# A change to a kernel

A Trainium2 kernel in Tile for eight cores. Each change is traced through the code before it is run; then its result is given, and at the end why.

## The inputs

From the reference program:

~~~python
kernel_name = 'mk_macaron_d1_jaxref_r8_ea3fe9'
_drawn_inputs = setup_float32
def setup_float32(seed: int=0):
    np.random.seed(seed)
    _w = jnp.asarray
    def _L0_attn_setup():
        import jax, jax.numpy as jnp
        import numpy as np
        import math
        WINDOW = 64
        N_HEAD = 16
        key = jax.random.key(0)
        ks = jax.random.split(key, 5)
        B, L, D = (2, 512, 128)
        s = 0.02
        return {'x': jax.random.normal(ks[0], (B, L, D), dtype=jnp.float32), 'Wq': jax.random.normal(ks[1], (D, D), dtype=jnp.float32) * s, 'bq': jnp.zeros((D,), jnp.float32), 'Wk': jax.random.normal(ks[2], (D, D), dtype=jnp.float32) * s, 'bk': jnp.zeros((D,), jnp.float32), 'Wv': jax.random.normal(ks[3], (D, D), dtype=jnp.float32) * s, 'bv': jnp.zeros((D,), jnp.float32), 'Wo': jax.random.normal(ks[4], (D, D), dtype=jnp.float32) * s, 'bo': jnp.zeros((D,), jnp.float32)}
    _L0_attn_in = _L0_attn_setup()
    def _L0_ffn_setup():
        import jax, jax.numpy as jnp
        import numpy as np
        B, L, D = (2, 128, 128)
        HID, E, K = (256, 8, 2)
        key = jax.random.key(0)
        ks = jax.random.split(key, 4)
        std = 0.02
        return {'x': jax.random.normal(ks[0], (B, L, D), dtype=jnp.float32), 'router_scale': jnp.ones((D,), dtype=jnp.float32), 'router_w': jax.random.normal(ks[1], (D, E), dtype=jnp.float32) * std, 'gating_w': jax.random.normal(ks[2], (E, 2, HID, D), dtype=jnp.float32) * std, 'linear_w': jax.random.normal(ks[3], (E, HID, D), dtype=jnp.float32) * std, 'per_expert_scale': jnp.ones((E,), dtype=jnp.float32)}
    _L0_ffn_in = _L0_ffn_setup()
    _d = {'L0_attn_x': _L0_attn_in['x'], 'L0_attn_Wq': _L0_attn_in['Wq'], 'L0_attn_bq': _L0_attn_in['bq'], 'L0_attn_Wk': _L0_attn_in['Wk'], 'L0_attn_bk': _L0_attn_in['bk'], 'L0_attn_Wv': _L0_attn_in['Wv'], 'L0_attn_bv': _L0_attn_in['bv'], 'L0_attn_Wo': _L0_attn_in['Wo'], 'L0_attn_bo': _L0_attn_in['bo'], 'L0_ffn_router_scale': _L0_ffn_in['router_scale'], 'L0_ffn_router_w': _L0_ffn_in['router_w'], 'L0_ffn_gating_w': _L0_ffn_in['gating_w'], 'L0_ffn_linear_w': _L0_ffn_in['linear_w'], 'L0_ffn_per_expert_scale': _L0_ffn_in['per_expert_scale']}
    _x0 = _d['L0_attn_x']
    _d['L0_attn_x'] = jax.random.normal(jax.random.fold_in(jax.random.key(0), 1), (16, 256, 128), dtype=_x0.dtype)
    del _x0
    return _d
def setup_float32(seed=0):
    import zlib
    import numpy as np
    out = dict(_drawn_inputs(seed))
    spreads = {'L0_attn_bq': (0.0, 0.8),
     'L0_attn_bk': (0.0, 0.8),
     'L0_attn_bv': (0.0, 0.381),
     'L0_attn_bo': (0.0, 0.1),
     'L0_ffn_router_scale': (1.0, 0.6),
     'L0_ffn_per_expert_scale': (1.0, 0.6)}
    factors = {'L0_attn_Wq': 8.0,
     'L0_attn_Wk': 8.0,
     'L0_attn_Wv': 8.0,
     'L0_ffn_router_w': 8.0,
     'L0_ffn_gating_w': 8.0,
     'L0_ffn_linear_w': 8.0}
    for name, (base, spread) in spreads.items():
        noise = np.random.default_rng([zlib.crc32(name.encode()), seed]).standard_normal(out[name].shape)
        drawn = base * np.exp(spread * noise) if base else spread * noise
        out[name] = jnp.asarray(drawn.astype(out[name].dtype))
    for name, factor in factors.items():
        out[name] = (out[name] * factor).astype(out[name].dtype)
    return out
def setup_inputs():
    return {k: jnp.asarray(v).astype(jnp.bfloat16) for k, v in setup_float32(0).items()}
~~~

## The kernel

This version passes the check below. Parts that the changes do not touch are left out, as marked.

~~~python
import math
import concourse.bass as bass
from concourse import mybir
from concourse.masks import make_identity
F32 = mybir.dt.float32
F32R = mybir.dt.float32r
F16 = mybir.dt.float16
BF16 = mybir.dt.bfloat16
ACT = mybir.ActivationFunctionType
OP = mybir.AluOpType
AX = mybir.AxisListType
NB = 2
TT = 2
D = 128
E = 8
H = 16
DH = 8
HID = 256
def input_shard_spec():
    return {"L0_attn_x": (("core_a", "core_b", "hbm"), None, None)}
def kernel(tc, ins, outs):
    nc = tc.nc
    with (
        tc.sbuf_pool(name="const", bufs=1) as cp,
        tc.sbuf_pool(name="work", bufs=2) as wp,
        tc.psum_pool(name="pg", bufs=2) as pg,
        tc.psum_pool(name="pm", bufs=2) as pm,
        tc.psum_pool(name="p1", bufs=1) as p1,
        tc.tile_pool(name="dram", bufs=1, space=bass.MemoryType.DRAM) as dp,
    ):
        Kernel(tc, nc, ins, outs, cp, wp, pg, pm, p1, dp).run()
ORDER = """
vo0 s32 mj mask vo1 st23 one selm st24 pw23 wr wt0 pw24 xn23 wa0 sh3 xn24 ~14 pt23 pes wt1 wd0 hi3 lo3
pt24 wa1 sh4 wd1 ~2 pl3 hi4 G0.0 lg3 lo4 z3 G0.1 mp3 ge0.0 ng0 H0.0 ng2 ge0.1 ng1 G0.3 th3 a10.0 G0.2
ge0.3 c3 H0.3 ge0.2 pc3 a10.3 H0.2 L2 wt2 cT3 a10.2 H0.1 W0 L0 wa2 wd2 pl4 L1 wt3 a10.1 L3 G0.4 D0.0 wa3
lg4 wd3 A0 G0.5 mp4 ge0.4 z4 H0.4 ge0.5 G0.6 th4 a10.4 H0.5 ge0.6 c4 H0.6 am0.1 D0.1 am0.0 G0.7 a10.5 D0.2
l0.0 ge0.7 am0.2 G1.2 D0.3 am0.4 l0.1 am0.3 ge1.2 H0.7 a10.6 l0.2 am0.5 A1 a10.7 l0.3 A2 H1.2 am0.7 am0.6
l0.4 pc4 a11.2 l0.5 G1.3 cT4 A3 l0.6 W1 ge1.3 H1.3 l0.7 a11.3 G1.1 D1.0 yT0 G1.4 ge1.1 py0 ge1.4 H1.4 st10
x10 H1.1 a11.4 G1.7 pw10 D1.1 G1.0 a11.1 ge1.7 H1.7 xn10 am1.3 D1.2 ge1.0 H1.0 am1.2 D1.3 pt10 a11.0 G1.6
am1.1 xa0 A4 a11.7 pq0 ge1.6 G1.5 am1.4 q0 am1.0 H1.6 k0 qe0 ge1.5 H1.5 a11.6 A5 kd0 X0 am1.7 l1.0 S0.0.1
a11.5 l1.1 pv0 mx0.0.3 am1.5 l1.2 va0 S0.1.0 mx0.0.2 l1.3 mx0.1.0 ~2 S0.1.1 am1.6 l1.4 mx0.1.1 ~3 l1.5
mx0.1.2 S0.0.0 vd0 A6 l1.6 mx0.1.3 ~3 l1.7 mx0.0.0 pm0.1 yT1 mT0.1 mx0.0.1 py1 P0.1.0 x11 st11 pm0.0
P0.1.1 ex0.1.0 pw11 mT0.0 ex0.1.1 xn11 ex0.1.3 ~13 pt11 P0.0.0 xa1 ex0.1.2 pq1 py2 ex0.0.0 po0.1 st12 q1
k1 P0.0.1 ex0.0.1 qe1 kd1 pw12 ro0.1 pv1 x12 ex0.0.2 S1.0.1 xn12 ex0.0.3 mx1.0.2 ~7 pt12 va1 ~2 S1.0.0
mx1.0.3 xa2 vd1 pot0.1 pq2 po0.0 oT0.1 mx1.0.0 q2 k2 pv2 qe2 ro0.0 va2 ~6 S2.1.1 mx1.0.1 ~2 pot0.0 oT0.0
mx2.1.3 ~8 pm1.0 pwo0.0 mT1.0 mx2.1.2 S2.1.0 pwo0.1 mx2.1.1 ~1 P1.0.0 mx2.1.0 ex1.0.1 x20 ~10 pm2.1
ex1.0.0 P1.0.1 st20 mT2.1 ex1.0.3 ~3 P2.1.0 pw20 ex1.0.2 ex2.1.0 sh0 xn20 ~9 P2.1.1 ex2.1.1 pt20 ex2.1.2
po1.0 xf0 ex2.1.3 ro1.0 ~4 pl0 Y0 lg0 hi0 ~7 po2.1 z0 mp0 pot1.0 J0.4 ro2.1 J0.7 th0 oT1.0 gl0.4 c0 ~9
pot2.1 pwo1.0 oT2.1 C0.0 gl0.7 x21 J0.1 pwo2.1 cs0.0 st21 J0.0 gl0.1 x22 C0.1 pw21 xs0.0 gl0.0 st22 ~3
J0.6 sh1 K0.0 cs0.1 K0.1 xn21 gl0.6 J0.3 a20.0 pt21 C0.3 kc0.1 xs0.1 J0.2 pw22 xf1 n0.0 xs0.3 gl0.3 K0.3
a20.1 pl1 gl0.2 hi1 K0.2 a20.3 C0.2 J1.0 cs0.2 a20.2 J1.1 sh2 K0.7 gl1.0 n0.1 lg1 xs0.2 K0.6 kc0.7 z1 n0.2
mp1 xn22 J0.5 th1 a20.6 K0.4 gl1.1 a20.7 n0.3 gl0.5 c1 pt22 a20.4 K0.5 xf2 C1.0 a20.5 J1.3 cs1.0 pl2 n0.4
hi2 J1.2 gl1.3 lg2 xs1.0 n0.5 gl1.2 z2 C1.1 mp2 n0.6 th2 xs1.1 K1.0 n0.7 kc1.0 c2 J2.0 F0 K1.3 gl2.0 C2.0
a21.0 K1.1 kc1.3 xs2.0 J2.3 J2.1 gl2.3 a21.1 K1.2 a21.3 C2.1 gl2.1 n1.0 a21.2 K2.0 n1.1 xs2.1 kc2.0 K2.1
n1.2 a22.1 J2.2 a22.0 n1.3 gl2.2 K2.2 F1 K2.3 a22.2 ~3 n2.0 a22.3 ~3 n2.1 ~3 n2.2 ~3 n2.3 F2
"""
OTHER = """
am0.0 am0.2 am0.3 am0.7 am1.2 am1.4 xs0.0 xs0.1 xs0.2 a20.1 a20.7 xs1.0 a21.0 a21.3 a22.0
""".split()
class Node:
    def __init__(self, name, eng, dur, reads, writes, fn, ready=0.0):
        self.name, self.eng, self.dur, self.fn, self.ready = name, eng, dur, fn, ready
        self.reads, self.writes = reads, writes
class Unit:
    def __init__(self, b, ts):
        self.b, self.ts, self.n = b, ts, len(ts)
        self.N = 128 * self.n
        self.base = 256 * b + 128 * ts[0]
        self.per = 2 // self.n
    def blocks(self, s):
        return [(e, k) for e in range(s * self.per, (s + 1) * self.per) for k in range(2)]
    @property
    def steps(self):
        return range(E // self.per)
class Kernel:
    def __init__(self, tc, nc, ins, outs, cp, wp, pg, pm, p1, dp=None):
        self.tc, self.nc, self.ins, self.outs = tc, nc, ins, outs
        self.cp, self.wp, self.pg, self.pm, self.p1, self.dp = cp, wp, pg, pm, p1, dp
        self.batches = [Unit(0, [0, 1]), Unit(1, [0, 1])]
        self.units = [Unit(0, [0, 1]), Unit(1, [0]), Unit(1, [1])]
        self.t = {}
        self.sum = None
    def misc(self, shape, dt=F32, name="misc"):
        return self.pm.tile(shape, dt, name=name, tag="misc")
    def loads(self):
        nc, cp, ins = self.nc, self.cp, self.ins
        x = ins["L0_attn_x"]
        self.xb = cp.tile([128, NB * TT, D], BF16, name="xb")
        nc.sync.dma_start(out=self.xb[:], in_=x[:, :, :].rearrange("b (t p) d -> p (b t) d", p=128))
        self.rwb = cp.tile([128, E], BF16, name="rwb")
        nc.scalar.dma_start(out=self.rwb[:], in_=ins["L0_ffn_router_w"][:, :])
        self.rsb = cp.tile([128, 1], BF16, name="rsb")
        nc.scalar.dma_start(out=self.rsb[:], in_=ins["L0_ffn_router_scale"].rearrange("(d o) -> d o", o=1))
        self.pesb = cp.tile([128, E], BF16, name="pesb")
        nc.scalar.dma_start(
            out=self.pesb[:],
            in_=ins["L0_ffn_per_expert_scale"].rearrange("(o e) -> o e", o=1).to_broadcast([128, E]),
        )
        self.gwn = cp.tile([128, 4 * E, D], BF16, name="gwn")
        gsrc = ins["L0_ffn_gating_w"].rearrange("e g (k p) d -> p (e g k) d", p=128)
        for i in range(4):
            nc.sync.dma_start(out=self.gwn[:, 8 * i:8 * i + 8, :], in_=gsrc[:, 8 * i:8 * i + 8, :])
        self.linb = cp.tile([128, 2 * E, D], BF16, name="linb")
        nc.sync.dma_start(out=self.linb[:], in_=ins["L0_ffn_linear_w"].rearrange("e (k p) d -> p (e k) d", p=128))
        self.wan = cp.tile([128, 4, D], BF16, name="wan")
        for i, n in enumerate(("Wq", "Wk", "Wv", "Wo")):
            nc.sync.dma_start(out=self.wan[:, i, :], in_=ins["L0_attn_" + n][:, :])
    def consts(self):
        nc, cp, ins = self.nc, self.cp, self.ins
        zero = self.zero = cp.tile([128, 512], BF16, name="zero")
        nc.vector.memset(zero[:], 0.0)
        warm = self.p1.tile([128, 512], F32, name="warm", tag="y")
        for i in range(9):
            nc.tensor.matmul(warm[:], zero[:, 0:128], zero[:])
        nc.scalar.preload_act_table(ACT.Gelu_apprx_tanh)
        self.idf = cp.tile([128, 128], F32, name="idf")
        make_identity(nc, self.idf[:])
        self.nhalf = cp.tile([128, NB * TT], F32, name="nhalf")
        nc.gpsimd.memset(self.nhalf[:], -0.5)
        self.idb = cp.tile([128, 128], BF16, name="idb")
        nc.vector.tensor_copy(self.idb[:], self.idf[:])
        self.idh = cp.tile([128, 128], F16, name="idh")
        nc.vector.tensor_copy(self.idh[:], self.idf[:])
    def bias_loads(self):
        nc, cp, ins = self.nc, self.cp, self.ins
        self.bcb = cp.tile([128, 3], BF16, name="bcb")
        for i, n in enumerate(("bq", "bk", "bv")):
            nc.sync.dma_start(out=self.bcb[:, i:i + 1], in_=ins["L0_attn_" + n].rearrange("(d o) -> d o", o=1))
        self.bo = cp.tile([1, D], BF16, name="bo")
        nc.sync.dma_start(out=self.bo[:], in_=ins["L0_attn_bo"].rearrange("(o d) -> o d", o=1))
    def const_nodes(self, node):
        nc, cp = self.nc, self.cp
        @node("wr", "DVE", .8, (), ["wr"], ready=12.0)
        def _():
            wr = self.wr = cp.tile([128, E], F32, name="wr")
            rs32 = cp.tile([128, 1], F32, name="rs32")
            nc.vector.tensor_copy(rs32[:], self.rsb[:])
            nc.vector.tensor_scalar(wr[:], self.rwb[:], rs32[:], 1.0 / math.sqrt(D), OP.mult, OP.mult)
            self.whl = cp.tile([128, 2, E], BF16, name="whl")
            nc.vector.tensor_copy(self.whl[:, 0, :], wr[:])
            nc.vector.tensor_sub(self.whl[:, 1, :], wr[:], self.whl[:, 0, :])
        @node("pes", "DVE", .08, (), ["pes"], ready=14.6)
        def _():
            self.pesq = cp.tile([128, E], F32, name="pesq")
            nc.vector.tensor_scalar(self.pesq[:], self.pesb[:], 0.25, None, OP.mult)
        @node("mj", "DVE", .2, (), ["mj"])
        def _():
            self.mj = cp.tile([128, 4], F32, name="mj")
            nc.vector.tensor_reduce(
                self.mj[:], self.idf[:].rearrange("p (g j r) -> p j g r", j=4, r=8), AX.XY, OP.add)
        @node("mask", "DVE", .2, ["mj"], ["mask"])
        def _():
            self.maskj = cp.tile([128, 4, 64], F16, name="maskj")
            nc.vector.tensor_copy(self.maskj[:], self.mj[:].unsqueeze(2).to_broadcast([128, 4, 64]))
        @node("s32", "DVE", .09, (), ["s32"])
        def _():
            self.s32 = cp.tile([128, 4], F32, name="s32")
            nc.vector.tensor_reduce(
                self.s32[:], self.idf[:].rearrange("p (g i) -> p i g", i=32)[:, 0:4, :], AX.X, OP.add)
        @node("selm", "Pool", .55, ["s32"], ["selm"])
        def _():
            self.selm = cp.tile([128, 4, 128], BF16, name="selm")
            nc.gpsimd.tensor_copy(self.selm[:], self.s32[:].unsqueeze(2).to_broadcast([128, 4, 128]))
        @node("one", "Pool", .22, (), ["one"])
        def _():
            self.bone = cp.tile([128, 64], F16, name="bone")
            nc.gpsimd.memset(self.bone[:], 1.0 / 32)
            self.one = cp.tile([1, 128], BF16, name="one")
            nc.gpsimd.memset(self.one[:], 1.0)
        for b in range(NB):
            @node(f"vo{b}", "Pool", .67, (), [f"vo{b}"])
            def _(b=b):
                v = self.vaug[b] = cp.tile([128, 4, H, 9], F16, name=f"vaug{b}")
                nc.gpsimd.memset(v[:], 1.0)
                nc.gpsimd.memset(v[64:128, 3, :, :], 0.0)
        for iu, u in enumerate(self.units):
            @node(f"ng{iu}", "Pool", .15 * u.n, (), [f"ng{iu}"])
            def _(u=u):
                u.negm = cp.tile([128, u.n, 4, 32], BF16, name=f"negm{u.base}")
                nc.gpsimd.memset(u.negm[:], 0.0)
    def attn_weights(self):
        nc, cp = self.nc, self.cp
        self.wop = cp.tile([128, 2, 2, 8, 8], BF16, name="wop")
# ... lines 184 to 195 left out
        self.wqkv = cp.tile([128, 3, 128], F32R, name="wqkv")
        nc.scalar.copy(self.wqkv[:], pt[:, 0:3, :])
        self.waT = cp.tile([128, 3, 128], F16, name="waT")
        nc.scalar.copy(self.waT[:], pt[:, 3:6, :])
        yield
        self.bcol = cp.tile([128, 3], F32, name="bcol")
        nc.vector.tensor_copy(self.bcol[:], self.bcb[:])
        self.bqs = cp.tile([128, 1], F32, name="bqs")
        nc.vector.tensor_scalar(self.bqs[:], self.bcol[:, 0:1], 1.0 / math.sqrt(DH), None, OP.mult)
        bvb = cp.tile([128, 128], F16, name="bvb")
        nc.vector.tensor_copy(bvb[:], self.bcol[:, 2:3].to_broadcast([128, 128]))
        yield
        pb = self.misc([128, 128], name="pb")
        nc.tensor.matmul(pb[:], bvb[:], self.waT[:, 2, :], start=True, stop=False)
        nc.tensor.matmul(pb[:], self.one[:], self.bo[:], start=False, stop=True)
        yield
        bias = cp.tile([128, 128], F32, name="bias")
        nc.scalar.copy(bias[:], pb[:])
        yield
        self.brow = cp.tile([128, 128], F16, name="brow")
        nc.gpsimd.tensor_copy(self.brow[:], bias[:])
        for r in (slice(32, 64), slice(96, 128)):
            nc.gpsimd.tensor_sub(self.brow[r], bias[r], self.brow[r])
        yield
    def gate_weights(self, node, i):
        nc, t = self.nc, self.t
        @node(f"wt{i}", "PE", .45, [], [f"g{i % 2}:ptg{i}"], ready=12.95 + 1.46 * i)
        def _():
            pt = t["ptg", i] = self.pg.tile([128, 8, 128], BF16, name="ptg", tag=f"g{i % 2}")
            for j in range(8):
                nc.tensor.transpose(pt[:, j, :], self.gwn[:, 8 * i + j, :], self.idb[:])
        @node(f"wa{i}", "ACT", .48, [f"g{i % 2}:ptg{i}"], [f"w{i}a"])
        def _():
            nc.scalar.copy(self.gwT[:, 8 * i:8 * i + 4, :], t["ptg", i][:, 0:4, :])
        act = f"wd{i}" in OTHER
        @node(f"wd{i}", "ACT" if act else "DVE", .48 if act else .33, [f"g{i % 2}:ptg{i}"], [f"w{i}b"])
        def _():
            (nc.scalar.copy if act else nc.vector.tensor_copy)(
                self.gwT[:, 8 * i + 4:8 * i + 8, :], t["ptg", i][:, 4:8, :])
    def keep_warm(self, n):
        if self.sum is None and "warm" not in self.t:
            self.t["warm"] = self.p1.tile([128, 512], F32, name="warm", tag="y")
        ap = self.t["warm"][:] if self.sum is None else self.sum
        while n:
            k = min(n, ap.shape[1] // 128)
            n -= k
            self.nc.tensor.matmul(ap[:, 0:128 * k], self.zero[:, 0:128], self.zero[:, 0:128 * k], start=self.sum is None,
                                  stop=self.sum is None, skip_group_check=True)
    def lin_weights(self, i):
        self.nc.gpsimd.tensor_copy(self.lin[:, 4 * i:4 * i + 4, :], self.linb[:, 4 * i:4 * i + 4, :])
    def transposed(self, xn, T):
        pt = self.misc([128, T * 128], name="pt")
        for t in range(T):
            self.nc.tensor.transpose(pt[:, 128 * t:128 * t + 128], xn[:, t, :], self.idf[:])
        return pt
    def nodes(self):
        nc, wp, pg, p1, t = self.nc, self.wp, self.pg, self.p1, self.t
        out = []
        def node(name, eng, dur, reads=(), writes=(), ready=0.0):
            def add(fn):
                out.append(Node(name, eng, dur, list(reads), list(writes), fn, ready))
                return fn
            return add
        U = self.units
        self.vaug = [None] * NB
        self.const_nodes(node)
        for i in range(4):
            self.gate_weights(node, i)
        for i in range(4):
            node(f"L{i}", "Pool", .55, [], [f"lin{i}"], ready=20.4)(lambda i=i: self.lin_weights(i))
        for i, (eng, dur, rd, wr) in enumerate((
                ("Pool", .46, [], ["wop"]), ("PE", .42, ["wop"], ["misc:ptw"]), ("ACT", .74, ["misc:ptw"], ["waT"]),
                ("DVE", .45, [], ["bcol"]), ("PE", .2, ["waT", "bcol", "one"], ["misc:pb"]),
                ("ACT", .16, ["misc:pb"], ["bias"]), ("Pool", 1.0, ["bias"], ["brow"]))):
            node(f"A{i}", eng, dur, rd, wr, ready=22.0 if i == 3 else 21.0)(lambda: next(self.A))
        for b, u in enumerate(self.batches):
            iu = 3 + b
            self.route_nodes(node, iu, u)
            @node(f"W{b}", "SP", 2.1, [f"cT{iu}"], [f"cd{b}"])
            def _(iu=iu):
                t["cd", iu] = self.dp.tile([E, 256], F32, name=f"cd{iu}")
                nc.sync.dma_start(out=t["cd", iu][:], in_=t["cT", iu][:])
            for p in range(E // 2):
                @node(f"D{b}.{p}", "SP", 1.3 if p else 3.5, [f"cbs{b}.{p - 1}" if p else f"cd{b}"], [f"cbs{b}.{p}"])
                def _(iu=iu, p=p):
                    c = t["cbs", iu, p] = wp.tile([128, 2, 256], F32, name=f"cbs{iu}{p}", bufs=1)
                    nc.sync.dma_start(out=c[:], in_=t["cd", iu][2 * p:2 * p + 2, :].rearrange(
                        "(o e) n -> o e n", o=1).to_broadcast([128, 2, 256]))
        for b, u in enumerate(self.batches):
            self.ffn1_nodes(node, b, u)
        for iu, u in enumerate(U):
# ... lines 287 to 293 left out
    def ffn1_nodes(self, node, iu, u):
        nc, wp, pg, p1, t = self.nc, self.wp, self.pg, self.p1, self.t
        shape = [128, 1, 2, u.N]
        for s in u.steps:
# ... lines 298 to 300 left out
            def gate(i, bl=bl, k=k):
                g = t[f"g{i}", k] = pg.tile([128, 2, u.N], F32, name=f"g{i}")
                for x, (e, kk) in enumerate(bl):
                    for n, h in enumerate((t["hi", 3 + iu], t["lo", 3 + iu])):
                        nc.tensor.matmul(g[:, x, :], self.gwT[:, 4 * e + 2 * i + kk, :], h[:],
                                         start=(n == 0), stop=(n == 1))
            node(f"G{k}", "PE", .53, ws + [f"hi{3 + iu}", f"lo{3 + iu}"], [f"g0:{k}"])(lambda gate=gate: gate(0))
            node(f"H{k}", "PE", .53, ws + [f"hi{3 + iu}", f"lo{3 + iu}"], [f"g1:{k}"])(lambda gate=gate: gate(1))
            @node(f"ge{k}", "ACT", .48, [f"g0:{k}"], [f"h:{k}"])
            def _(k=k):
                t["h", k] = wp.tile([128, 2, u.N], F32, name="h0", bufs=4)
                nc.scalar.activation(t["h", k][:], t["g0", k][:], ACT.Gelu_apprx_tanh)
            @node(f"a1{k}", "DVE", .6, [f"g1:{k}", f"h:{k}"], [f"a1:{k}"])
            def _(k=k):
                t["a1", k] = wp.tile([128, 2, u.N], F32, name="a1", bufs=8)
                nc.vector.tensor_tensor(t["a1", k][:], t["g1", k][:], t["h", k][:], OP.mult)
            dve = f"am{k}" in OTHER
            @node(f"am{k}", "DVE" if dve else "Pool", .6 if dve else 1.22,
                  [f"a1:{k}", f"cbs{iu}.{s // 2}"], [f"a:{k}"])
            def _(k=k, s=s, dve=dve):
                a = t["a", k] = wp.tile(shape, F32R, name="a", bufs=8)
                c = t["cbs", 3 + iu, s // 2][:, s % 2:s % 2 + 1, :]
                (nc.vector if dve else nc.gpsimd).tensor_tensor(
                    a[:], t["a1", k][:].rearrange("p (e k) n -> p e k n", k=2),
                    c.unsqueeze(2).to_broadcast(shape), OP.mult)
            @node(f"l{k}", "PE", .27,
                  [f"a:{k}"] + sorted({f"lin{e // 2}" for e, _ in bl}) + ([f"y:{iu}"] if s else []), [f"y:{iu}"])
            def _(k=k, s=s, bl=bl):
                if s == 0:
                    t["y", iu] = p1.tile([128, u.N], F32, name="y")
                    t.pop("warm", None)
                self.sum = t["y", iu][:] if s < E - 1 else None
                for x, (e, kk) in enumerate(bl):
                    w, a = self.lin[:, 2 * e + kk, :], t["a", k][:].rearrange("p e k n -> p (e k) n")[:, x, :]
                    nc.tensor.matmul(t["y", iu][:], w, a, start=(e == 0 and kk == 0), stop=False, skip_group_check=True)
                if s == E - 1:
                    for x in range(u.n):
                        nc.tensor.matmul(t["y", iu][:, 128 * x:128 * x + 128], self.xb[:, u.base // 128 + x, :], self.idb[:],
                                         start=False, stop=True, skip_group_check=True)
        @node(f"yT{iu}", "ACT", .26, [f"y:{iu}"], [f"yT{iu}"])
        def _():
            t["yT", iu] = wp.tile([128, u.N], F32, name=f"yT{iu}", bufs=1)
            nc.scalar.copy(t["yT", iu][:], t["y", iu][:])
        for i, v in enumerate(self.units):
            if v.b != u.b:
                continue
            @node(f"py{i}", "PE", .14 * v.n, [f"yT{iu}"], [f"misc:py{i}"])
            def _(i=i, v=v):
                t["py", i] = self.misc([128, v.n, D], name="py")
                for x in range(v.n):
                    c = 128 * (v.ts[0] + x)
                    nc.tensor.transpose(t["py", i][:, x, :], t["yT", iu][:, c:c + 128], self.idf[:])
            @node(f"x1{i}", "ACT", .26 if v.n == 2 else .16, [f"misc:py{i}", f"ve1{i}"], [f"x1{i}"])
            def _(i=i, v=v):
                t["x1", i] = wp.tile([128, v.n, D], F32, name=f"x1{i}", bufs=1)
                nc.scalar.copy(t["x1", i][:], t["py", i][:])
    def source(self, key, iu):
        return self.xb[:, 2 * iu - 6:2 * iu - 4, :] if iu > 2 else self.t["py" if key == "1" else "x2", iu]
    def norm_nodes(self, node, iu, u, key):
# ... lines 360 to 364 left out
        def _():
            x = self.source(key, iu)
            st = wp.tile([128, u.n, 6], F32, name="st" + k, bufs=1)
            mv = t["mv", k] = wp.tile([128, u.n, 2], F32, name="mv" + k, bufs=1)
            for i in range(u.n):
                nc.vector.bn_stats(st[:, i, :], x[:, i, :])
            for i in range(u.n):
                nc.vector.bn_aggr(mv[:, i, :], st[:, i, :])
            t["ve", k] = wp.tile([128, u.n], F32, name="ve" + k, bufs=1)
            nc.vector.tensor_scalar(t["ve", k][:], mv[:, :, 1], 1e-5, None, OP.add)
        @node(f"pw{k}", "Pool", .66 if two else .5, [f"ve{k}"], [f"rs{k}"])
        def _():
            t["rs", k] = wp.tile([128, u.n], F32, name="rs" + k, bufs=1)
            nc.gpsimd.tensor_tensor(t["rs", k][:], t["ve", k][:], self.nhalf[:, 0:u.n], OP.pow)
        @node(f"xn{k}", "DVE", .26 * u.n, [f"rs{k}"] + src + ([f"x1{iu}"] if key == "1" else []), [f"xn{k}"])
        def _():
            x, mv, rs = self.source(key, iu), t["mv", k], t["rs", k]
            xn = t["xn", k] = wp.tile([128, u.n, D], F32, name="xn" + k, bufs=1)
            for i in range(u.n):
                nc.vector.tensor_scalar(
                    xn[:, i, :], x[:, i, :], mv[:, i, 0:1], rs[:, i:i + 1], OP.subtract, OP.mult)
        @node(f"pt{k}", "PE", .22 * u.n, [f"xn{k}"], [f"misc:pt{k}"])
        def _():
            t["pt", k] = self.transposed(t["xn", k], u.n)
    def attn_nodes(self, node, iu, u):
        nc, wp, pg, p1, t = self.nc, self.wp, self.pg, self.p1, self.t
        self.norm_nodes(node, iu, u, "1")
        two, t0, b = u.n == 2, u.ts[0], u.b
        @node(f"xa{iu}", "ACT", .26 if two else .16, [f"misc:pt1{iu}"], [f"xa{iu}"])
        def _():
            if ("xaT", b) not in t:
                t["xaT", b] = wp.tile([128, TT * 128], F32R, name=f"xaT{b}", bufs=1)
                t["kT", b] = wp.tile([128, 64 + TT * 128], F16, name=f"kT{b}", bufs=1)
            nc.scalar.copy(t["xaT", b][:, 128 * t0:128 * t0 + u.N], t["pt", f"1{iu}"][:])
        xcols = slice(128 * t0, 128 * t0 + u.N)
        @node(f"pq{iu}", "PE", .4 if two else .3, [f"xa{iu}", "waT"], [f"misc:pq{iu}"])
        def _():
            t["pq", iu] = self.misc([128, 2, u.N], name="pq")
            for i in range(2):
                nc.tensor.matmul(t["pq", iu][:, i, :], self.wqkv[:, i, :], t["xaT", b][:, xcols])
        @node(f"q{iu}", "ACT", .36 if two else .25, [f"misc:pq{iu}", "bcol"], [f"q{iu}"])
        def _():
            t["q", iu] = wp.tile([128, u.N], F16, name=f"q{iu}", bufs=1)
            nc.scalar.activation(t["q", iu][:], t["pq", iu][:, 0, :], ACT.Identity, bias=self.bqs[:],
                                 scale=1.0 / math.sqrt(DH))
        @node(f"qe{iu}", "DVE", .6 if two else .33, [f"q{iu}", "mask"], [f"qe{iu}"])
        def _():
            qe = t["qe", iu] = wp.tile([128, 2 * u.n, 4, 64], F16, name=f"qe{iu}", bufs=1)
            shape = [128, 2 * u.n, 4, 64]
            nc.vector.tensor_tensor(
                qe[:], t["q", iu][:].rearrange("p (c n) -> p c n", n=64).unsqueeze(2).to_broadcast(shape),
                self.maskj[:].unsqueeze(1).to_broadcast(shape), OP.mult)
        @node(f"k{iu}", "ACT", .36 if two else .25, [f"misc:pq{iu}", "bcol"], [f"k{iu}"])
        def _():
            nc.scalar.activation(t["kT", b][:, 64 + 128 * t0:64 + 128 * t0 + u.N], t["pq", iu][:, 1, :],
                                 ACT.Identity, bias=self.bcol[:, 1:2])
# ... lines 421 to 429 left out
        def _():
            pv = t["pv", iu] = self.misc([128, w1 - w0, 128], name="pv")
            for w in range(w0, w1):
                nc.tensor.matmul(pv[:, w - w0, :], t["xaT", b][:, 64 * w:64 * w + 128], self.wqkv[:, 2, :])
        @node(f"va{iu}", "ACT", .16 + .1 * (w1 - w0 - 1), [f"misc:pv{iu}", f"vo{b}"], [f"va{iu}"])
        def _():
            nc.scalar.copy(va()[:, w0:w1, :, 0:8], t["pv", iu][:].rearrange("p w (h r) -> p w h r", r=8))
# ... lines 437 to 443 left out
        def keys(c, g):
            return t["kT", b][32 * g:32 * g + 32, 64 * c:64 * c + 128]
        def queries(c, g, j, n):
            return t["qe", iu][32 * g:32 * g + 32, c - 2 * t0, j:j + n, :].rearrange("p j q -> p (j q)")
        for tt in u.ts:
            for h in range(2):
                ks = [f"{iu}.{tt}.{g}" for g in (2 * h, 2 * h + 1)]
                @node(f"S{iu}.{tt}.{h}", "PE", .36, [f"qe{iu}"] + t[f"kdeps{iu}"], [f"g{1 - h}:S{k}" for k in ks])
                def _(tt=tt, h=h, ks=ks):
                    for k in ks:
                        t["S", k] = pg.tile([128, 2, 2, 128], F32, name="s", tag=f"g{1 - h}")
                    for c2 in range(2):
                        for jj in range(2):
                            for i, k in enumerate(ks):
                                g, c = 2 * h + i, 2 * tt + c2
                                nc.tensor.matmul(t["S", k][:, c2, jj, :], queries(c, g, 2 * jj, 2), keys(c, g))
                for i, k in enumerate(ks):
                    @node(f"mx{k}", "DVE", .6, [f"g{1 - h}:S{k}", f"ng{iu}"], [f"mx{k}"])
                    def _(tt=tt, g=2 * h + i, k=k):
                        nc.vector.tensor_reduce(
                            u.negm[:, tt - t0, g, 0:4], t["S", k][:].rearrange("p a b k -> p (a b) k"),
                            AX.X, OP.max, negate=True)
        for tt in u.ts:
            k = f"{iu}.{tt}"
            @node(f"pm{k}", "PE", .1, [f"mx{k}.{g}" for g in range(4)], [f"misc:pm{k}"])
            def _(tt=tt, k=k):
                t["pm", k] = self.misc([128, 128], BF16, name="pmx")
                nc.tensor.transpose(t["pm", k][:], u.negm[:, tt - t0, :, :].rearrange("p g i -> p (g i)"), self.idb[:])
            @node(f"mT{k}", "ACT", .16, [f"misc:pm{k}"], [f"mT{k}"])
            def _(k=k):
                t["mT", k] = wp.tile([128, 128], BF16, name=f"mT{k}", bufs=1)
                nc.scalar.copy(t["mT", k][:], t["pm", k][:])
        for tt in u.ts:
            i = tt - t0
            for h in range(2):
                ks = [f"{iu}.{tt}.{g}" for g in (2 * h, 2 * h + 1)]
                @node(f"P{iu}.{tt}.{h}", "PE", .65, [f"mT{iu}.{tt}", "selm", f"qe{iu}"] + t[f"kdeps{iu}"],
                      [f"g{h}:P{k}" for k in ks])
                def _(tt=tt, h=h, ks=ks):
                    for k in ks:
                        t["sT", k] = pg.tile([128, 2, 256], F32, name="sT", tag=f"g{h}")
                    for c2 in range(2):
                        c = 2 * tt + c2
                        for i, k in enumerate(ks):
                            g = 2 * h + i
                            nc.tensor.matmul(t["sT", k][:, c2, :], keys(c, g), queries(c, g, 0, 4),
                                             start=True, stop=False, skip_group_check=True)
                        for jj in range(2):
                            for i, k in enumerate(ks):
                                g = 2 * h + i
                                nc.tensor.matmul(
                                    t["sT", k][:, c2, 128 * jj:128 * jj + 128],
                                    self.selm[32 * g:32 * g + 32, 2 * c2 + jj, :],
                                    t["mT", f"{iu}.{tt}"][32 * g:32 * g + 32, :],
                                    start=False, stop=(jj == 1), skip_group_check=True)
                for i, k in enumerate(ks):
                    @node(f"ex{k}", "ACT", .48, [f"g{h}:P{k}"], [f"p{k}"])
                    def _(tt=tt, g=2 * h + i, k=k):
                        if ("p", iu, tt) not in t:
                            t["p", iu, tt] = wp.tile([128, 4, 512], F16, name=f"p{iu}{tt}", bufs=1)
                        nc.scalar.activation(
                            t["p", iu, tt][:, g, :], t["sT", k][:].rearrange("p a n -> p (a n)"), ACT.Exp)
            @node(f"po{iu}.{tt}", "PE", .45, vdep + [f"p{iu}.{tt}.{g}" for g in range(4)], [f"cb:po{iu}.{tt}"])
            def _(tt=tt):
                po = t["po", iu, tt] = p1.tile([128, 2, 8, 9], F32, name="po", tag="cb")
                p = t["p", iu, tt]
                for c2 in range(2):
                    c = 2 * tt + c2
                    var = 3 if c == 0 else c - 1
                    for gp in range(8):
                        g, jj = gp // 2, gp % 2
                        for j in range(2):
                            i = 256 * c2 + 128 * jj + 64 * j
                            nc.tensor.matmul(
                                po[64 * j:64 * j + 64, c2, gp, :], p[:, g, i:i + 64], va()[:, var, 2 * gp + j, :])
            @node(f"ro{iu}.{tt}", "DVE", .9, [f"cb:po{iu}.{tt}"], [f"o{iu}.{tt}"])
            def _(tt=tt):
                po = t["po", iu, tt]
                rec = wp.tile([128, 2, 8], F32, name="rec")
                o = t["o", iu, tt] = wp.tile([128, 2, 8, 8], F16, name=f"o{iu}{tt}", bufs=1)
                nc.vector.reciprocal(rec[:], po[:, :, :, 8])
                nc.vector.tensor_tensor(
                    o[:], po[:, :, :, 0:8], rec[:].unsqueeze(3).to_broadcast([128, 2, 8, 8]), OP.mult)
            @node(f"pot{iu}.{tt}", "PE", .1, [f"o{iu}.{tt}"], [f"misc:pot{iu}.{tt}"])
            def _(tt=tt):
                t["pot", iu, tt] = self.misc([128, 128], F16, name="pot")
                nc.tensor.transpose(
                    t["pot", iu, tt][:], t["o", iu, tt][:].rearrange("p a g r -> p (a g r)"), self.idh[:])
            @node(f"oT{iu}.{tt}", "ACT", .16, [f"misc:pot{iu}.{tt}"], [f"oT{iu}.{tt}"])
            def _(tt=tt):
                t["oT", iu, tt] = wp.tile([128, 128], F16, name=f"oT{iu}{tt}", bufs=1)
                nc.scalar.copy(t["oT", iu, tt][:], t["pot", iu, tt][:])
            @node(f"pwo{iu}.{tt}", "PE", .35, [f"oT{iu}.{tt}", "brow", "one"] + ([f"misc:pwo{iu}"] if tt > t0 else []),
                  [f"misc:pwo{iu}"])
            def _(tt=tt, i=tt - t0):
                if i == 0:
                    t["pwo", iu] = self.misc([128, u.n, D], name="pwo")
                pw, oT = t["pwo", iu], t["oT", iu, tt]
                for c2 in range(2):
                    r = slice(64 * c2, 64 * c2 + 64)
                    for j in range(2):
                        nc.tensor.matmul(pw[r, i, :], oT[r, 64 * j:64 * j + 64], self.waT[r, j, :],
                                         start=(j == 0), stop=False)
                    nc.tensor.matmul(pw[r, i, :], self.bone[r, :], self.brow[r, :], start=False, stop=True)
        @node(f"x2{iu}", "DVE", .33 if two else .2, [f"misc:pwo{iu}", f"x1{iu}"], [f"x2{iu}"])
        def _():
            t["x2", iu] = wp.tile([128, u.n, D], F32, name=f"x2{iu}", bufs=1)
            nc.vector.tensor_add(t["x2", iu][:], t["pwo", iu][:], t["x1", iu][:])
    def route_nodes(self, node, iu, u):
# ... lines 553 to 556 left out
        if iu > 2:
            @node(f"hi{iu}", "ACT", .26, [f"misc:pt{k}"], [f"hi{iu}"])
            def _():
                t["hi", iu] = wp.tile([128, u.N], BF16, name=f"hi2{iu}", bufs=1)
                nc.scalar.copy(t["hi", iu][:], t["pt", k][:])
            @node(f"lo{iu}", "DVE", .33, [f"misc:pt{k}", f"hi{iu}"], [f"lo{iu}"])
            def _():
                t["lo", iu] = wp.tile([128, u.N], BF16, name=f"lo2{iu}", bufs=1)
                nc.vector.tensor_sub(t["lo", iu][:], t["pt", k][:], t["hi", iu][:])
        else:
            @node(f"xf{iu}", "ACT", .26 if two else .16, [f"misc:pt{k}"], [f"xf{iu}"])
            def _():
                t["xf", iu] = wp.tile([128, u.N], F32, name=f"xf{iu}", bufs=1)
                nc.scalar.copy(t["xf", iu][:], t["pt", k][:])
            @node(f"hi{iu}", "DVE", .33 if two else .2, [f"misc:pt{k}", f"xf{iu}"], [f"hi{iu}"])
            def _():
                t["hi", iu] = wp.tile([128, u.N], BF16, name=f"hi2{iu}", bufs=1)
                nc.vector.tensor_copy(t["hi", iu][:], t["pt", k][:])
        @node(f"sh{iu}", "Pool", 1.6 if two else 1.4, [f"rs{k}"], [f"sh{iu}"])
        def _():
            rs, mv = t["rs", k], t["mv", k]
            v2 = wp.tile([128, T], F32, name="v2" + k, bufs=1)
            nc.gpsimd.tensor_tensor(v2[:], rs[:], rs[:], OP.mult)
            nc.gpsimd.tensor_tensor(v2[:], v2[:], mv[:, :, 1], OP.mult)
            nc.gpsimd.tensor_scalar(v2[:], v2[:], 1e-6, None, OP.add)
            sh = t["sh", iu] = wp.tile([128, T], F32, name="sh" + k, bufs=1)
            nc.gpsimd.tensor_tensor(sh[:], v2[:], self.nhalf[:, 0:T], OP.pow)
            ns = t["ns", iu] = wp.tile([128, T], F32, name="ns" + k, bufs=1)
            nc.gpsimd.tensor_tensor(ns[:], sh[:], self.nhalf[:, 0:T], OP.mult)
        @node(f"pl{iu}", "PE", .12, ([f"hi{iu}", f"lo{iu}"] if iu > 2 else [f"xf{iu}"]) + ["wr"], [f"misc:pl{iu}"])
        def _():
            pl = t["pl", iu] = self.misc([128, T, E], name="pl")
            for x in range(T):
                if iu < 3:
                    nc.tensor.matmul(pl[:, x, :], t["xf", iu][:, 128 * x:128 * x + 128], self.wr[:])
                    continue
                for i, h in enumerate((t["hi", iu], t["lo", iu])):
                    for j in range(2):
                        nc.tensor.matmul(pl[:, x, :], h[:, 128 * x:128 * x + 128], self.whl[:, j, :],
                                         start=(i == 0 and j == 0), stop=(i == 1 and j == 1))
        @node(f"lg{iu}", "DVE", .08 * T, [f"misc:pl{iu}"], [f"lg{iu}"])
        def _():
            m8 = t["m8", iu] = wp.tile([128, T, 8], F32, name="m8" + k, bufs=1)
            for x in range(T):
                nc.vector.max(m8[:, x, :], t["pl", iu][:, x, :])
        @node(f"z{iu}", "DVE", .07 * T, [f"lg{iu}", f"sh{iu}"], [f"z{iu}"])
        def _():
            z = t["z", iu] = wp.tile([128, T], F32, name="z" + k, bufs=1)
            m8 = t["m8", iu]
            for x in range(T):
                nc.vector.scalar_tensor_tensor(
                    z[:, x:x + 1], m8[:, x, 0:1], m8[:, x, 1:2], t["ns", iu][:, x:x + 1], OP.add, OP.mult)
        @node(f"mp{iu}", "DVE", .08 * T, [f"misc:pl{iu}", f"lg{iu}", "pes"], [f"mp{iu}"])
        def _():
            mp = t["mp", iu] = wp.tile([128, T, E], F32, name="mp" + k, bufs=1)
            for x in range(T):
                nc.vector.scalar_tensor_tensor(
                    mp[:, x, :], t["pl", iu][:, x, :], t["m8", iu][:, x, 1:2], self.pesq[:], OP.is_ge, OP.mult)
        @node(f"th{iu}", "ACT", .12 * T, [f"misc:pl{iu}", f"z{iu}", f"mp{iu}"], [f"th{iu}"])
        def _():
            th = t["th", iu] = wp.tile([128, T, E], F32, name="th" + k, bufs=1)
            for x in range(T):
                nc.scalar.activation(th[:, x, :], t["pl", iu][:, x, :], ACT.Tanh,
                                     bias=t["z", iu][:, x:x + 1], scale=t["sh", iu][:, x:x + 1])
        @node(f"c{iu}", "DVE", .1, [f"th{iu}", f"mp{iu}"], [f"c{iu}"])
        def _():
            c = t["c", iu] = wp.tile([128, T, E], F32 if iu > 2 else F16, name="c" + k, bufs=1)
            nc.vector.scalar_tensor_tensor(c[:], t["th", iu][:], 1.0, t["mp", iu][:], OP.add, OP.mult)
# ... lines 625 to 627 left out
        def _():
            t["pc", iu] = self.misc([E, T, 128], name="pc")
            for x in range(T):
                nc.tensor.transpose(t["pc", iu][:, x, :], t["c", iu][:, x, :], self.idf[:])
# ... lines 632 to 634 left out
        def _():
            t["cT", iu] = wp.tile([E, u.N], F32, name=f"cT2{iu}", bufs=1)
            (nc.scalar.copy if act else nc.vector.tensor_copy)(
                t["cT", iu][:], t["pc", iu][:].rearrange("p t k -> p (t k)"))
    def ffn2_nodes(self, node, iu, u):
        nc, wp, pg, p1, t = self.nc, self.wp, self.pg, self.p1, self.t
        ne = 2 * u.per
        for p in range(E // ne):
            @node(f"C{iu}.{p}", "PE", .27, [f"c{iu}"], [f"cb:C{iu}.{p}"])
            def _(p=p):
                cb = t["cb2", iu, p] = p1.tile([128, ne, u.N], F32, name="cb2", tag="cb")
                for i in range(ne):
                    e = ne * p + i
                    for x in range(u.n):
                        nc.tensor.matmul(cb[:, i, 128 * x:128 * x + 128],
                                         t["c", iu][:, x, e:e + 1].to_broadcast([128, 128]), self.idh[:])
            copied = f"xs{iu}.{p}" in OTHER
            if copied:
                @node(f"cs{iu}.{p}", "ACT", .48, [f"cb:C{iu}.{p}"], [f"cs:{iu}.{p}"])
                def _(p=p):
                    t["cs", iu, p] = wp.tile([128, ne, u.N], BF16, name="cs", bufs=3)
                    nc.scalar.copy(t["cs", iu, p][:], t["cb2", iu, p][:])
            @node(f"xs{iu}.{p}", "DVE", .33 if copied else .6,
                  [f"cs:{iu}.{p}" if copied else f"cb:C{iu}.{p}", f"hi{iu}"], [f"xs:{iu}.{p}"])
            def _(p=p, copied=copied):
                xs = t["xs", iu, p] = wp.tile([128, ne, u.N], BF16, name="xs", bufs=6)
                nc.vector.tensor_tensor(xs[:], t["cs" if copied else "cb2", iu, p][:],
                                        t["hi", iu][:].unsqueeze(1).to_broadcast([128, ne, u.N]), OP.mult)
        for s in u.steps:
            k, bl = f"{iu}.{s}", u.blocks(s)
            @node(f"J{k}", "PE", .27, [f"hi{iu}"], [f"g0:J{k}"])
            def _(k=k, bl=bl):
                g = t["J", k] = pg.tile([128, len(bl), u.N], F32, name="g0")
                for x, (e, kk) in enumerate(bl):
                    nc.tensor.matmul(g[:, x, :], self.gwT[:, 4 * e + kk, :], t["hi", iu][:])
            @node(f"gl{k}", "ACT", .48, [f"g0:J{k}"], [f"h2:{k}"])
            def _(k=k, bl=bl):
                t["h2", k] = wp.tile([128, len(bl), u.N], BF16, name="h2", bufs=10)
                nc.scalar.activation(t["h2", k][:], t["J", k][:], ACT.Gelu_apprx_tanh)
            @node(f"K{k}", "PE", .27, sorted({f"xs:{iu}.{e // ne}" for e, _ in bl}), [f"g1:K{k}"])
            def _(k=k, bl=bl):
                g = t["K", k] = pg.tile([128, len(bl), u.N], F32, name="g1")
                for x, (e, kk) in enumerate(bl):
                    nc.tensor.matmul(g[:, x, :], self.gwT[:, 4 * e + 2 + kk, :], t["xs", iu, e // ne][:, e % ne, :])
            if f"a2{k}" in OTHER:
                @node(f"kc{k}", "ACT", .48, [f"g1:K{k}"], [f"kc:{k}"])
                def _(k=k, bl=bl):
                    t["kc", k] = wp.tile([128, len(bl), u.N], BF16, name="kc", bufs=4)
                    nc.scalar.copy(t["kc", k][:], t["K", k][:])
                @node(f"a2{k}", "Pool", 1.22, [f"kc:{k}", f"h2:{k}"], [f"a2:{k}"])
                def _(k=k, bl=bl):
                    t["a2", k] = wp.tile([128, len(bl), u.N], BF16, name="a2", bufs=6)
                    nc.gpsimd.tensor_tensor(t["a2", k][:], t["kc", k][:], t["h2", k][:], OP.mult)
            else:
                @node(f"a2{k}", "DVE", .6, [f"g1:K{k}", f"h2:{k}"], [f"a2:{k}"])
                def _(k=k, bl=bl):
                    t["a2", k] = wp.tile([128, len(bl), u.N], BF16, name="a2", bufs=6)
                    nc.vector.tensor_tensor(t["a2", k][:], t["K", k][:], t["h2", k][:], OP.mult)
            @node(f"n{k}", "PE", .27, [f"a2:{k}"] + ([f"y:f{iu}"] if s else []), [f"y:f{iu}"])
            def _(k=k, s=s, bl=bl):
                if s == 0:
                    t["y2", iu] = p1.tile([128, u.n, D], F32, name="y2", tag="y")
                    t.pop("warm", None)
                self.sum = t["y2", iu][:].rearrange("p i d -> p (i d)") if s < u.steps[-1] else None
                for x, (e, kk) in enumerate(bl):
                    for i in range(u.n):
                        nc.tensor.matmul(
                            t["y2", iu][:, i, :], t["a2", k][:, x, 128 * i:128 * i + 128], self.linb[:, 2 * e + kk, :],
                            start=(e == 0 and kk == 0 and i == 0), stop=(e == E - 1 and kk == 1), skip_group_check=True)
        node(f"F{iu}", "DVE", .33 if u.n == 2 else .2, [f"y:f{iu}"], [f"out{iu}"])(lambda: self.finish(iu))
    def run(self):
        nc, tc, cp, wp = self.nc, self.tc, self.cp, self.wp
        E_ = mybir.EngineType
        U = self.units
        every = [cp.tile([128, 8, u.n, D], BF16, name=f"every{u.base}") for u in U]
        mine = [cp.tile([128, u.n, D], BF16, name=f"mine{u.base}") for u in U]
        out = self.outs[0].rearrange("(r b) (t p) d -> b t p r d", b=NB, p=128)
        with tc.collective(replica_groups=[list(range(8))], shared_outs=[e[:] for e in every], sems=len(U)) as cc:
            def finish(i):
                u = U[i]
                nc.vector.tensor_add(mine[i][:], self.t["y2", i][:], self.t["x2", i][:])
                inc = cc.remote_dma_broadcast_einops(
                    every[i][:].rearrange("p r t d -> p r (t d)"), mine[i][:].rearrange("p t d -> p (t d)"),
                    remote_sem=cc.sems[i], repeat="R p f -> S p R f")
                cc.wait_inc(cc.sems[i], inc, acquire=[every[i][:]])
                for j, t in enumerate(u.ts):
                    nc.sync.dma_start(out=out[u.b, t], in_=every[i][:, :, j, :])
            self.finish = finish
            with tc.manual_schedule(engines={E_.PE, E_.DVE, E_.Pool, E_.Activation}):
                self.loads()
                self.bias_loads()
                self.consts()
                self.A = self.attn_weights()
                self.gwT = cp.tile([128, 4 * E, D], BF16, name="gwT")
                self.lin = cp.tile([128, 2 * E, D], F32R, name="lin")
                nodes = {n.name: n for n in self.nodes()}
                order = ORDER.split()
                for name in order:
                    if name[0] == "~":
                        self.keep_warm(int(name[1:]))
                    else:
                        nodes[name].fn()
~~~

## The check

Each version is built for the chip and then run in the instruction-level simulator with its race detector on. The run must end, and the outputs must be finite and agree with the reference within bounds. A version can fail by a data race, a semaphore race, a deadlock, NaN or inf, wrong values, a read of memory that it has not written, or a refusal by the build. The simulator fills memory that was never written with NaN and refuses most reads of bytes that still belong to an earlier tile. Tile gives a tile its slot at its first write; tiles of one tag take their slots in the order in which the code first writes them, while other ready work may be reordered; a deadlock over slots is found when the kernel is built.

## Change 1, to the kernel above

~~~diff
--- before.py
+++ after.py
@@ -30,29 +30,30 @@
     ):
         Kernel(tc, nc, ins, outs, cp, wp, pg, pm, p1, dp).run()
 ORDER = """
-vo0 s32 mj mask vo1 st23 one selm st24 pw23 wr wt0 pw24 xn23 wa0 sh3 xn24 ~14 pt23 pes wt1 wd0 hi3 lo3
+vo0 s32 mj mask vo1 st23 one selm st24 pw23 wr wt0 pw24 xn23 wa0 sh3 xn24 ~16 pt23 pes wt1 wd0 hi3 lo3
 pt24 wa1 sh4 wd1 ~2 pl3 hi4 G0.0 lg3 lo4 z3 G0.1 mp3 ge0.0 ng0 H0.0 ng2 ge0.1 ng1 G0.3 th3 a10.0 G0.2
 ge0.3 c3 H0.3 ge0.2 pc3 a10.3 H0.2 L2 wt2 cT3 a10.2 H0.1 W0 L0 wa2 wd2 pl4 L1 wt3 a10.1 L3 G0.4 D0.0 wa3
 lg4 wd3 A0 G0.5 mp4 ge0.4 z4 H0.4 ge0.5 G0.6 th4 a10.4 H0.5 ge0.6 c4 H0.6 am0.1 D0.1 am0.0 G0.7 a10.5 D0.2
 l0.0 ge0.7 am0.2 G1.2 D0.3 am0.4 l0.1 am0.3 ge1.2 H0.7 a10.6 l0.2 am0.5 A1 a10.7 l0.3 A2 H1.2 am0.7 am0.6
 l0.4 pc4 a11.2 l0.5 G1.3 cT4 A3 l0.6 W1 ge1.3 H1.3 l0.7 a11.3 G1.1 D1.0 yT0 G1.4 ge1.1 py0 ge1.4 H1.4 st10
 x10 H1.1 a11.4 G1.7 pw10 D1.1 G1.0 a11.1 ge1.7 H1.7 xn10 am1.3 D1.2 ge1.0 H1.0 am1.2 D1.3 pt10 a11.0 G1.6
-am1.1 xa0 A4 a11.7 pq0 ge1.6 G1.5 am1.4 q0 am1.0 H1.6 k0 qe0 ge1.5 H1.5 a11.6 A5 kd0 X0 am1.7 l1.0 S0.0.1
-a11.5 l1.1 pv0 mx0.0.3 am1.5 l1.2 va0 S0.1.0 mx0.0.2 l1.3 mx0.1.0 ~2 S0.1.1 am1.6 l1.4 mx0.1.1 ~3 l1.5
-mx0.1.2 S0.0.0 vd0 A6 l1.6 mx0.1.3 ~3 l1.7 mx0.0.0 pm0.1 yT1 mT0.1 mx0.0.1 py1 P0.1.0 x11 st11 pm0.0
-P0.1.1 ex0.1.0 pw11 mT0.0 ex0.1.1 xn11 ex0.1.3 ~13 pt11 P0.0.0 xa1 ex0.1.2 pq1 py2 ex0.0.0 po0.1 st12 q1
-k1 P0.0.1 ex0.0.1 qe1 kd1 pw12 ro0.1 pv1 x12 ex0.0.2 S1.0.1 xn12 ex0.0.3 mx1.0.2 ~7 pt12 va1 ~2 S1.0.0
-mx1.0.3 xa2 vd1 pot0.1 pq2 po0.0 oT0.1 mx1.0.0 q2 k2 pv2 qe2 ro0.0 va2 ~6 S2.1.1 mx1.0.1 ~2 pot0.0 oT0.0
-mx2.1.3 ~8 pm1.0 pwo0.0 mT1.0 mx2.1.2 S2.1.0 pwo0.1 mx2.1.1 ~1 P1.0.0 mx2.1.0 ex1.0.1 x20 ~10 pm2.1
-ex1.0.0 P1.0.1 st20 mT2.1 ex1.0.3 ~3 P2.1.0 pw20 ex1.0.2 ex2.1.0 sh0 xn20 ~9 P2.1.1 ex2.1.1 pt20 ex2.1.2
-po1.0 xf0 ex2.1.3 ro1.0 ~4 pl0 Y0 lg0 hi0 ~7 po2.1 z0 mp0 pot1.0 J0.4 ro2.1 J0.7 th0 oT1.0 gl0.4 c0 ~9
-pot2.1 pwo1.0 oT2.1 C0.0 gl0.7 x21 J0.1 pwo2.1 cs0.0 st21 J0.0 gl0.1 x22 C0.1 pw21 xs0.0 gl0.0 st22 ~3
-J0.6 sh1 K0.0 cs0.1 K0.1 xn21 gl0.6 J0.3 a20.0 pt21 C0.3 kc0.1 xs0.1 J0.2 pw22 xf1 n0.0 xs0.3 gl0.3 K0.3
-a20.1 pl1 gl0.2 hi1 K0.2 a20.3 C0.2 J1.0 cs0.2 a20.2 J1.1 sh2 K0.7 gl1.0 n0.1 lg1 xs0.2 K0.6 kc0.7 z1 n0.2
-mp1 xn22 J0.5 th1 a20.6 K0.4 gl1.1 a20.7 n0.3 gl0.5 c1 pt22 a20.4 K0.5 xf2 C1.0 a20.5 J1.3 cs1.0 pl2 n0.4
-hi2 J1.2 gl1.3 lg2 xs1.0 n0.5 gl1.2 z2 C1.1 mp2 n0.6 th2 xs1.1 K1.0 n0.7 kc1.0 c2 J2.0 F0 K1.3 gl2.0 C2.0
-a21.0 K1.1 kc1.3 xs2.0 J2.3 J2.1 gl2.3 a21.1 K1.2 a21.3 C2.1 gl2.1 n1.0 a21.2 K2.0 n1.1 xs2.1 kc2.0 K2.1
-n1.2 a22.1 J2.2 a22.0 n1.3 gl2.2 K2.2 F1 K2.3 a22.2 ~3 n2.0 a22.3 ~3 n2.1 ~3 n2.2 ~3 n2.3 F2
+am1.1 xa0 A4 a11.7 pq0 ge1.6 G1.5 am1.4 q0 am1.0 H1.6 k0 qe0 ge1.5 H1.5 a11.6 A5 kd0 X0 am1.7 ~1 l1.0
+S0.0.1 a11.5 l1.1 pv0 mx0.0.3 am1.5 l1.2 va0 S0.1.0 mx0.0.2 l1.3 mx0.1.0 ~2 S0.1.1 am1.6 l1.4 mx0.1.1 ~3
+l1.5 mx0.1.2 ~1 S0.0.0 vd0 A6 l1.6 mx0.1.3 ~3 l1.7 mx0.0.0 ~1 pm0.1 yT1 mT0.1 mx0.0.1 ~8 py1 P0.1.0 x11
+st11 pm0.0 P0.1.1 ex0.1.0 pw11 mT0.0 ex0.1.1 xn11 ex0.1.3 ~14 pt11 ~1 P0.0.0 xa1 ex0.1.2 ~1 pq1 ~1 py2
+ex0.0.0 ~1 po0.1 st12 q1 k1 P0.0.1 ex0.0.1 qe1 kd1 pw12 ro0.1 pv1 x12 ex0.0.2 S1.0.1 xn12 ex0.0.3 mx1.0.2
+~7 pt12 va1 ~2 S1.0.0 mx1.0.3 xa2 vd1 pot0.1 pq2 po0.0 oT0.1 mx1.0.0 q2 k2 pv2 qe2 ro0.0 va2 ~6 S2.1.1
+mx1.0.1 ~2 pot0.0 oT0.0 mx2.1.3 ~8 pm1.0 pwo0.0 mT1.0 mx2.1.2 S2.1.0 pwo0.1 mx2.1.1 ~2 P1.0.0 mx2.1.0
+ex1.0.1 x20 ~11 pm2.1 ex1.0.0 ~1 P1.0.1 st20 mT2.1 ex1.0.3 ~5 P2.1.0 pw20 ex1.0.2 ex2.1.0 sh0 xn20 ~10
+P2.1.1 ex2.1.1 pt20 ex2.1.2 po1.0 xf0 ex2.1.3 ro1.0 ~4 pl0 Y0 lg0 hi0 ~7 po2.1 z0 mp0 pot1.0 J0.4 ro2.1
+J0.7 th0 oT1.0 gl0.4 c0 ~9 pot2.1 pwo1.0 oT2.1 C0.0 gl0.7 x21 J0.1 pwo2.1 cs0.0 st21 J0.0 gl0.1 x22 C0.1
+pw21 xs0.0 gl0.0 st22 J0.6 sh1 K0.0 cs0.1 K0.1 xn21 gl0.6 J0.3 a20.0 pt21 C0.3 kc0.1 xs0.1 J0.2 pw22 xf1
+n0.0 xs0.3 gl0.3 K0.3 a20.1 pl1 gl0.2 hi1 K0.2 a20.3 C0.2 J1.0 cs0.2 a20.2 J1.1 sh2 K0.7 gl1.0 n0.1 lg1
+xs0.2 K0.6 kc0.7 z1 n0.2 mp1 xn22 J0.5 th1 a20.6 K0.4 gl1.1 a20.7 n0.3 gl0.5 c1 pt22 a20.4 K0.5 xf2 C1.0
+a20.5 J1.3 cs1.0 pl2 n0.4 hi2 J1.2 gl1.3 lg2 xs1.0 n0.5 gl1.2 z2 C1.1 mp2 n0.6 th2 xs1.1 K1.0 n0.7 kc1.0
+c2 J2.0 F0 K1.3 gl2.0 C2.0 a21.0 K1.1 kc1.3 xs2.0 J2.3 J2.1 gl2.3 a21.1 K1.2 a21.3 C2.1 gl2.1 n1.0 a21.2
+K2.0 n1.1 xs2.1 kc2.0 K2.1 n1.2 a22.1 J2.2 a22.0 n1.3 gl2.2 K2.2 F1 K2.3 a22.2 n2.0 a22.3 ~4 n2.1 ~4 n2.2
+~4 n2.3 F2
 """
 OTHER = """
 am0.0 am0.2 am0.3 am0.7 am1.2 am1.4 xs0.0 xs0.1 xs0.2 a20.1 a20.7 xs1.0 a21.0 a21.3 a22.0
@@ -234,7 +235,7 @@
                 self.gwT[:, 8 * i + 4:8 * i + 8, :], t["ptg", i][:, 4:8, :])
     def keep_warm(self, n):
         if self.sum is None and "warm" not in self.t:
-            self.t["warm"] = self.p1.tile([128, 512], F32, name="warm", tag="y")
+            self.t["warm"] = self.p1.tile([128, 512], F32, name="warm", tag="cb")
         ap = self.t["warm"][:] if self.sum is None else self.sum
         while n:
             k = min(n, ap.shape[1] // 128)
@@ -328,8 +329,6 @@
             def _(k=k, s=s, bl=bl):
                 if s == 0:
                     t["y", iu] = p1.tile([128, u.N], F32, name="y")
-                    t.pop("warm", None)
-                self.sum = t["y", iu][:] if s < E - 1 else None
                 for x, (e, kk) in enumerate(bl):
                     w, a = self.lin[:, 2 * e + kk, :], t["a", k][:].rearrange("p e k n -> p (e k) n")[:, x, :]
                     nc.tensor.matmul(t["y", iu][:], w, a, start=(e == 0 and kk == 0), stop=False, skip_group_check=True)
@@ -694,7 +693,6 @@
             def _(k=k, s=s, bl=bl):
                 if s == 0:
                     t["y2", iu] = p1.tile([128, u.n, D], F32, name="y2", tag="y")
-                    t.pop("warm", None)
                 self.sum = t["y2", iu][:].rearrange("p i d -> p (i d)") if s < u.steps[-1] else None
                 for x, (e, kk) in enumerate(bl):
                     for i in range(u.n):
~~~

### Trace

**Step 1. The hunks, in diff order.**
- ORDER, first line: `~14` becomes `~16`. This is two more warm-up matmul blocks on PE, touching the PSUM tile behind `t["warm"]`.
- ORDER, later lines: `~1` entries are added (before `l1.0`, `S0.0.0`, `pm0.1`, `P0.0.0` and others), `~8` is added before `py1`, several counts change, one `~3` after `st22` goes, and the tail `~3` entries become `~4` with one removed. No named node appears to move; the rest is reflowed.
- `keep_warm`: the `warm` tile's tag goes from `"y"` to `"cb"`. Both live in pool `p1`, `bufs=1`.
- `l` nodes (first FFN): `t.pop("warm", None)` is removed, and so is the assignment of `self.sum`. This touches the lifetime of `t["warm"]` and the target of `keep_warm`.
- `n` nodes (second FFN): `t.pop("warm", None)` is removed; the `self.sum` assignment stays.

**Step 2. Space in PSUM.** `pg` has tags g0 and g1 at two slots each, so 4 banks: a `[128, 2, 256]` F32 tile is 2048 bytes. `pm` has tag misc at two slots, so 2 banks. `p1` has tags y and cb at one slot each, so 2 banks. The total is 8 of 8. `warm` is 512 × 4 = 2048 bytes, exactly one bank. A slot is sized to the largest tile of its tag, and cb already holds `cb2` of 2048 bytes. No growth results.

**Step 3. What `keep_warm` now targets.** `self.sum` starts as None in `__init__`. With the `l` assignment gone, the only printed writer is the `n` node. From `~16` up to `n0.0`, every `~` therefore takes `ap = self.t["warm"][:]`. The guard `if self.sum is None and "warm" not in self.t` creates the tile once, at `~16`. The trips at `~16`: n=16, k=min(16,4)=4, four matmuls of 512 columns, each `start=True, stop=True`. A later `~1` makes k=1, one matmul over columns 0:128. Operands are `self.zero`, memset in `consts`. Operands and shapes are legal, and no unwritten bytes are read.

**Step 4. Does warm-up now disturb the first FFN's sum?** The `y` tile of tag y has its own slot, and `~1` before `l1.0`, `~2` before `S0.1.1` and so on write the cb slot instead. The older `warm` of `consts` (tag y, nine matmuls) has no accessor after `consts`, so the first `y` of `l0.0` can take that slot after it. `y` for batch 1 follows the release of batch 0's `y`, whose last reader is `yT0`, an ACT copy ahead of `l1.0` in the order. The accumulators are untouched, with `start` only at `e == 0 and kk == 0`. This question closes well.

**Step 5. Who else uses tag cb, and when?** Two printed writers exist: `po = t["po", iu, tt] = p1.tile([128, 2, 8, 9], F32, name="po", tag="cb")` and `cb = t["cb2", iu, p] = p1.tile([128, ne, u.N], F32, name="cb2", tag="cb")`. In the new ORDER the first of these is `po0.1`, just after `ex0.0.0 ~1`. The `~` entries before it all write `warm`: `~16`, `~2`, `~1`, `~2`, `~3`, `~1`, `~3`, `~1`, `~8`, `~14`, `~1`, `~1`, `~1`, `~1`. Up to there cb has the one tenant.

**Step 6. Does the code still use `warm` after `po0.1`?** After `po0.1` comes `... S1.0.1 xn12 ex0.0.3 mx1.0.2 ~7 pt12`. At that `~7`, `self.sum` is still None, since `n0.0` comes several lines later. `"warm"` is still in `self.t`: neither printed `pop` remains. So no new tile is made and `ap` is the same old tile. Trips: k=4, then k=3, two matmuls into the tile first written at `~16`. The same follows for `~2` before `S1.0.0`, `~6` before `S2.1.1`, `~8`, `~2`, `~11`, `~1`, `~5`, `~10`, `~4`, `~7`, and last `~9` before `pot2.1`.

**Step 7. What that does to the slot.** Tag cb has one slot. A tile's release depends on all of its accessors, so `warm` gives up the slot only after that last `~9`. The first matmul of `po0.1` needs the slot and must wait for the release. Both are PE instructions, and PE is among the engines in `tc.manual_schedule(engines={E_.PE, ...})`, so PE's order is the ORDER order: `po0.1` precedes `~7`. PE stops at the first matmul of `po0.1` waiting for a release that needs PE matmuls queued behind it. No other engine can supply that release.

**Step 8. Could something drop the old handle in between?** In the code before the change, the `pop` in `l` and `n` stood beside each new tag-y tile, so a later `~` made a fresh tile. The new `po` and `cb2` lines carry no such `pop`. Parts of `nodes`, `ffn1_nodes` and `route_nodes` are left out, the nodes `X0` and `Y0` among them; they are not guessed at. `X0` comes before `po0.1`, and a pop there would only make a later `~` allocate a fresh tile ahead of `po0.1`, still in use at `~7`. `Y0` comes long after `~7`. The suspicion stands.

**Step 9. The remaining places.** With `n0.0`, `self.sum` becomes `y2`'s view, and the tail `~4` entries add zero with `start=False` to a live accumulator; for unit 2 it has 128 columns, so k=1 each. Values would not change. Between `n0.7` and `n1.0`, and between `n1.3` and `n2.0`, no `~` occurs, so `warm` is not touched there. The `~3` that stood before the removed `a22.3` neighbour only disappears. These hold.

**Step 10. Weighing.** The one fault is the life of `warm` in the one-slot tag cb, which spans `po0.1`, its rival for the slot, in a fixed PE order. It is certain on every schedule, and it is met while the kernel is built, before any value or race could be seen. The forecast is a deadlock over the cb slot at `po0.1`.

Verdict before the run: it deadlocks (chance of passing: 4 in 100).

### Result

The version deadlocked.

~~~text
concourse.bass_interp.DeadlockException: Deadlock detected!
Tile po_905 (needed by I-906, InstMatmult from kernel.py::516) is waiting for a slot of tag 'cb' of pool 'p1' (bufs=1); all of that tag's slots are held by warm_243.
If the tiles on a line above must be live at the same time, raise bufs= for their tag or give some of them another tag.
Core 0, ins I-907, InstMatmult from kernel.py::516 deadlocked waiting for instruction I-906, InstMatmult from kernel.py::516 to start in instruction I-907
Core 0, ins I-908, InstMatmult from kernel.py::516 deadlocked waiting for instruction I-907, InstMatmult from kernel.py::516 to start in instruction I-908
Core 0, ins I-910, InstMatmult from kernel.py::516 deadlocked waiting for instruction I-909, InstMatmult from kernels/tile_own_0
~~~

## Trying a fix

Steps 6 to 8 found this fault: `po_905`, needed by I-906, waits for the sole `cb` slot held by `warm_243`, which later warm-ups still write. A repair must drop the handle beside every new `cb` tenant, `cb2` included, retaining the change's separate warm-up tile.

~~~diff
--- before.py
+++ after.py
@@ -505,4 +505,5 @@
             @node(f"po{iu}.{tt}", "PE", .45, vdep + [f"p{iu}.{tt}.{g}" for g in range(4)], [f"cb:po{iu}.{tt}"])
             def _(tt=tt):
+                t.pop("warm", None)
                 po = t["po", iu, tt] = p1.tile([128, 2, 8, 9], F32, name="po", tag="cb")
                 p = t["p", iu, tt]
@@ -642,4 +643,5 @@
             @node(f"C{iu}.{p}", "PE", .27, [f"c{iu}"], [f"cb:C{iu}.{p}"])
             def _(p=p):
+                t.pop("warm", None)
                 cb = t["cb2", iu, p] = p1.tile([128, ne, u.N], F32, name="cb2", tag="cb")
                 for i in range(ne):
~~~

Each old `warm` now ends before its rival. The new risk is a fresh `warm` waiting for `po`: the first `~` after each `po` node is `~7`, `~6`, `~4` and `~9`, and each follows the matching `ro` in ORDER, so its release needs no later PE work. No `~` touches `warm` after `C0.0`, because the tail writes `y2`. PSUM stays at 8 banks. A left-out use of `cb` is the remaining doubt. Chance of passing: 92 in 100.

The patched version passed the check.

The run confirms that `warm` and `po` now share the `cb` slot in turn; the patched version was not run on a chip. The patch cures the fault and keeps the separate warm-up tile. The tiles made at `~7`, `~6`, `~4` and `~9` now wait for the matching `ro`, which they did not have to do before the change, when `warm` had tag `y`. "must drop the handle beside every new `cb` tenant" is false: no `~` uses `warm` after `C0.0`, so the `cb2` pop is a precaution.

## Why change 1 failed

A tile gives up its slot only after its last accessor, so in a pool with one slot per tag no use of the old tile may stand behind the next tile's first write in a fixed engine order. The rule comes from the check's slot rules, the code and the message. Before the change `warm` had tag y and was popped at each new tag-y tile, so `po` had cb without it.

On a chip. The build stops while the instructions are being ordered, so no program exists and nothing reaches a chip.

The trace in hindsight. Steps 6 and 7 decided it. The message settles the doubt left in step 8 about left-out `X0` and `Y0`: no unseen line freed the slot for `po`.

Step 9 is false where it says "the removed `a22.3` neighbour": `a22.3` stays, and the entry that went is the `~3` between `a22.2` and `n2.0`. The list in step 6 omits the `~2` before `pot0.0`; recounted, thirteen `~` entries follow `po0.1` up to `~9`, and the step names twelve. Neither slip touches the cause. The fourteen entries of step 5 recount correctly. The trace named no second fault, and the patched version showed none.

To carry over. When a filler tile moves to another tag of a one-buffer pool, list each tile of that tag in the fixed engine order and check that no later use of the old handle stands behind the next tile's first write. When a `pop` of a cached tile is removed, ask which tile now ends its life.
